# A change to a kernel

A Trainium2 kernel in raw Bass. Each change is traced through the code before it is run; then its result is given, and at the end why.

## The inputs

From the reference program:

~~~python
kernel_name = 'mk_recurrent_d1_jaxref_r8_f1a464'
_drawn_inputs = setup_inputs
def setup_inputs(seed: int=0):
    np.random.seed(seed)
    _w = jnp.asarray
    def _L0_attn_setup():
        import jax, jax.numpy as jnp
        import numpy as np
        HIDDEN = 256
        HEADS = 16
        HEAD_DIM = HIDDEN // HEADS
        NEG = -10000000000.0
        key = jax.random.key(seed)
        k1, k2, k3 = jax.random.split(key, 3)
        x = jax.random.normal(k1, (2, 256, HIDDEN), dtype=jnp.float32)
        w_qkv = jax.random.normal(k2, (HIDDEN, 3 * HIDDEN), dtype=jnp.float32) / np.sqrt(HIDDEN)
        w_out = jax.random.normal(k3, (HIDDEN, HIDDEN), dtype=jnp.float32) / np.sqrt(HIDDEN)
        return {'x': x, 'w_qkv': w_qkv, 'w_out': w_out}
    _L0_attn_in = _L0_attn_setup()
    def _L0_ffn_setup():
        import jax, jax.numpy as jnp
        import numpy as np
        N_BLOCKS = 6
        DIM = 256
        HIDDEN = 4 * DIM
        LN_EPS = 1e-05
        W_SCALE = 0.02
        def _block(x, w1, b1, w2, b2):
            h = jax.nn.gelu(jnp.einsum('bsd,hd->bsh', x, w1) + b1, approximate=False)
            return jnp.einsum('bsh,dh->bsd', h, w2) + b2 + x
        def _layernorm(x, g, b):
            mu = jnp.mean(x, axis=-1, keepdims=True)
            var = jnp.mean(jnp.square(x - mu), axis=-1, keepdims=True)
            return (x - mu) * jax.lax.rsqrt(var + LN_EPS) * g + b
        key = jax.random.key(seed)
        ks = jax.random.split(key, 4)
        x = jax.random.normal(ks[0], (4, 256, DIM), dtype=jnp.float32)
        W1 = jax.random.normal(ks[1], (N_BLOCKS, HIDDEN, DIM), dtype=jnp.float32) * W_SCALE
        B1 = jnp.zeros((N_BLOCKS, HIDDEN), dtype=jnp.float32)
        W2 = jax.random.normal(ks[2], (N_BLOCKS, DIM, HIDDEN), dtype=jnp.float32) * W_SCALE
        B2 = jnp.zeros((N_BLOCKS, DIM), dtype=jnp.float32)
        LN_G = jnp.ones((N_BLOCKS - 1, DIM), dtype=jnp.float32)
        LN_B = jnp.zeros((N_BLOCKS - 1, DIM), dtype=jnp.float32)
        return {'x': x, 'W1': W1, 'B1': B1, 'W2': W2, 'B2': B2, 'LN_G': LN_G, 'LN_B': LN_B}
    _L0_ffn_in = _L0_ffn_setup()
    _d = {'L0_attn_x': _L0_attn_in['x'], 'L0_attn_w_qkv': _L0_attn_in['w_qkv'], 'L0_attn_w_out': _L0_attn_in['w_out'], 'L0_ffn_W1': _L0_ffn_in['W1'], 'L0_ffn_B1': _L0_ffn_in['B1'], 'L0_ffn_W2': _L0_ffn_in['W2'], 'L0_ffn_B2': _L0_ffn_in['B2'], 'L0_ffn_LN_G': _L0_ffn_in['LN_G'], 'L0_ffn_LN_B': _L0_ffn_in['LN_B']}
    _x0 = _d['L0_attn_x']
    _d['L0_attn_x'] = jax.random.normal(jax.random.fold_in(jax.random.key(seed), 1), (4, 1024, 256), dtype=_x0.dtype)
    del _x0
    return _d
def setup_inputs(seed=0):
    import zlib
    import numpy as np
    out = dict(_drawn_inputs(seed))
    spreads = {'L0_ffn_B1': (0.0, 0.8),
     'L0_ffn_B2': (0.0, 0.363),
     'L0_ffn_LN_G': (1.0, 0.568),
     'L0_ffn_LN_B': (0.0, 0.443)}
    factors = {}
    for name, (base, spread) in spreads.items():
        noise = np.random.default_rng([zlib.crc32(name.encode()), seed]).standard_normal(out[name].shape)
        drawn = base * np.exp(spread * noise) if base else spread * noise
        out[name] = jnp.asarray(drawn.astype(out[name].dtype))
    for name, factor in factors.items():
        out[name] = (out[name] * factor).astype(out[name].dtype)
    return out
~~~

## The kernel

This version passes the check below. Parts that the changes do not touch are left out, as marked.

~~~python
from contextlib import ExitStack
import concourse.bass as bass
from concourse import mybir
F32 = mybir.dt.float32
F32R = mybir.dt.float32r
BF16 = mybir.dt.bfloat16
ALU = mybir.AluOpType
ACT = mybir.ActivationFunctionType
AX_X = mybir.AxisListType.X
P = 128
BATCH, SEQ, DIM = 4, 1024, 256
TOK = BATCH * SEQ
HEADS, HD = 16, 16
HALVES = DIM // P
GT = 512
TILES = GT // P
GROUPS = TOK // GT
PAIRS = GROUPS // 2
BLOCKS = 6
HID = 4 * DIM
CH = HID // P
EPS = 1e-5
HG = 4
QT = SEQ // P
BANK = 512
PARTS = 2
STACK = 3 * HD
ROWS = STACK + PARTS
# ... lines 29 to 35 stand in the diff
NEG = -1.0e30
class Bufs:
    def __init__(self, nc, ctx):
        self.nc, self.ctx = nc, ctx
    def sb(self, name, shape, dt=F32):
        return self.ctx.enter_context(self.nc.sbuf_tensor(name, shape, dt))
    def ps(self, name, shape, dt=F32):
        return self.ctx.enter_context(self.nc.psum_tensor(name, shape, dt))
    def sem(self, name):
        return self.ctx.enter_context(self.nc.semaphore(name))
def max_pieces():
    pieces = []
    for qt in range(QT):
        for half in range(1 + qt // HG):
            keys = min(P * (qt + 1) - BANK * half, BANK)
            columns = min(BANK // keys, PAIR)
            pieces += [(qt, half, c, columns, keys) for c in range(0, PAIR, columns)]
    return pieces
PIECES = max_pieces()
NP = len(PIECES)
TURN_AFTER = 4
STORES = 2 * PARTS * 16
def lay_out_stacks(sp, scratch, ones, n, laid):
    bt, hg = divmod(n, HG)
    for to, src, order in ((scratch["sq"], scratch["q"], (0, 0, 1)), (scratch["sk"], scratch["k"], (0, 1, 0))):
        for side in range(2):
            first = HG * HD * hg + PAIR * HD * side
            for r, part in enumerate(order):
                rows = src[first:first + PAIR * HD, part, SEQ * bt:SEQ * (bt + 1)].rearrange("(c d) n -> d c n", d=HD)
                sp.dma_start(to[n, SIDE * side + r * HD:SIDE * side + (r + 1) * HD, :, :], rows).then_inc(laid, 16)
    for side in range(2):
        to = scratch["sk"][n, SIDE * side + STACK:SIDE * side + ROWS, :, :].rearrange("a c (t q) -> a (c t) q", q=P)
        sp.dma_start(to, ones[:].broadcast_to([PARTS, PAIR * QT, P])).then_inc(laid, 16)
LAYING = 2 * 2 * 3 + 2
def load_stacks(sp, scratch, to_q, to_k, n, loaded):
    for to, src in ((to_q, scratch["sq"]), (to_k, scratch["sk"])):
        for side in range(2):
            rows = slice(SIDE * side, SIDE * side + ROWS)
# ... lines 74 to 81 stand in the diff
        s.q, s.k = stack_views(keep["mq"]), stack_views(keep["mk"])
        s.apart = None
        s.causal, s.ident = keep["causal"], keep["ident"]
        s.unused = b.sb("x_unused", [P, 2, 2, BANK], BF16)
        s.mx = [b.sb(f"x_mx{u}", [P, 2, HG, QT]) for u in range(2)]
        s.nm = b.sb("x_nm", [P, PARTS, HG * QT])
        s.nmt = b.sb("x_nmt", [PARTS * HG * QT, P])
        s.loaded = [b.sem(f"x_loaded{u}") for u in range(2)]
        s.done, s.maxed = b.sem("x_done"), b.sem("x_maxed")
        s.chain, s.nm_ready, s.stored = b.sem("x_chain"), b.sem("x_nm_ready"), b.sem("x_stored")
        s.visits = []
        for m in range(N_GROUPS):
            for p in range(NP):
                s.visits.append((m, p))
                if m and p == TURN_AFTER:
                    s.visits.append((m - 1, NP))
        s.visits.append((N_GROUPS - 1, NP))
        s.at = {visit: i for i, visit in enumerate(s.visits)}
    def of_side(s, m, side):
        return s.apart[m % 2] if side and m < AHEAD else s.q[m % 2]
    def load(s, sp, m):
        if m >= 2:
            sp.wait_ge(s.done, s.at[m - 2, NP - 1] + 1)
        for side in range(2):
            rows = slice(SIDE * side, SIDE * side + STACK)
            sp.dma_start(s.of_side(m, side)[rows, :, :].bitcast(F32), s.scratch["sq"][m, rows, :, :]).then_inc(s.loaded[m % 2], 16)
            sp.dma_start(s.k[m % 2][rows, :, :].bitcast(F32), s.scratch["sk"][m, rows, :, :]).then_inc(s.loaded[m % 2], 16)
    def store(s, sp, m):
        sp.wait_ge(s.maxed, 2 * s.at[m, NP] + 2)
        for part in range(PARTS):
            for side in range(2):
                first = part * HG * QT + side * PAIR * QT
                row = SIDE * side + STACK + part
                to = s.scratch["sq"][m, row:row + 1, :, :].rearrange("a c (t q) -> a (c t) q", q=P)
                sp.dma_start(to, s.nmt[first:first + PAIR * QT, :]).then_inc(s.stored, 16)
    def pe_visit(s, pe, s_ps, v, whole):
        m, p = s.visits[v]
        if p == NP:
            pe.wait_ge(s.nm_ready, m + 1)
            pe.wait_ge(s.maxed, 2 * v)
            s.nc.tensor.transpose(s_ps[0:PARTS * HG * QT, 0, 0:P], s.nm[:].rearrange("p a m -> p (a m)"), s.ident[:]).then_inc(s.done, 1)
            return
        if p == 0:
            pe.wait_ge(s.loaded[m % 2], LOADS * 16 * (m // 2 + 1))
        qt, half, first, columns, keys = PIECES[p]
        for c in range(columns):
            for side in range(2):
                if c == 0 and v:
                    pe.wait_ge(s.maxed, 2 * v - 1 + side)
                rows = slice(0, P) if whole else slice(SIDE * side, SIDE * side + STACK)
# ... lines 132 to 134 left out
    def dve_visit(s, dve, s_ps, v):
        m, p = s.visits[v]
        dve.wait_ge(s.done, v + 1)
        if p == NP:
            if m:
                dve.wait_ge(s.stored, STORES * m)
            s.nc.vector.tensor_copy(s.nmt[:], s_ps[0:PARTS * HG * QT, 0, 0:P]).then_inc(s.maxed, 2)
            return
        qt, half, first, columns, keys = PIECES[p]
        mx = s.mx[m % 2]
        if qt // HG != half:
            s.nc.vector.reduce_max(mx[:, half, first::PAIR, qt], s_ps[:, :, 0:keys], AX_X).then_inc(s.maxed, 2)
        else:
            for side in range(2):
                for c in range(columns):
                    h = PAIR * side + first + c
                    i = s.nc.vector.tensor_tensor_reduce(s.unused[:, v % 2, side, c * keys:(c + 1) * keys], s_ps[:, side, c * keys:(c + 1) * keys],
                                                         s.causal[:, BANK - keys:BANK], 1.0, NEG, ALU.add, ALU.max, mx[:, half, h:h + 1, qt])
# ... lines 153 to 155 left out
    def dve_negate(s, dve, m, step):
        mx, nc = s.mx[m % 2], s.nc
        flat = mx[:, 0, :, :].rearrange("p h t -> p (h t)")
        if step == 0:
            dve.wait_ge(s.maxed, 2 * s.at[m, NP - 1] + 2)
            nc.vector.tensor_tensor(mx[:, 0, :, QT // 2:QT], mx[:, 0, :, QT // 2:QT], mx[:, 1, :, QT // 2:QT], ALU.max).then_inc(s.chain, 1)
        elif step == 1:
# ... lines 163 to 167 left out
def weight_piece(sp, keep, w1t, w2t, i, g, loaded):
    w1v = w1t.rearrange("i (c p) h -> i p c h", p=P)
    sp.dma_start(keep["raw1"][g % 2][:], w1v[i][:, :, P * g:P * (g + 1)]).then_inc(loaded[g % 2], 16)
    sp.dma_start(keep["raw2"][g % 2][:], w2t[i, P * g:P * (g + 1), :]).then_inc(loaded[g % 2], 16)
def split_piece(nc, dve, keep, par, g, high, high_count):
    cols = slice(P * g, P * (g + 1))
    w1h, w1l, w2h, w2l = (keep[n][par] for n in ("w1h", "w1l", "w2h", "w2l"))
    raw1, raw2 = keep["raw1"][g % 2], keep["raw2"][g % 2]
    nc.vector.tensor_copy(w1h[:, :, cols], raw1[:])
    nc.vector.tensor_copy(w2h[:, g, :], raw2[:]).then_inc(high, 1)
# ... lines 178 to 185 stand in the diff
        w_raw = b.sb("p_w_raw", [P, HALVES, 3 * DIM])
# ... lines 187 to 195 stand in the diff
        rstd = [b.sb(f"p_rstd{u}", [P, TILES]) for u in range(2)]
        tr_ps = b.ps("p_tr_ps", [P, HALVES, GT])
        qk_ps = [b.ps(f"p_qk_ps{m}", [P, GT]) for m in range(4)]
# ... lines 199 to 212 stand in the diff
        block = ctx.enter_context(nc.Block())
        @block.sync
        def _(sp):
            xg = x.rearrange("(g j p) d -> g p j d", p=P, j=TILES)
            def load_x(g):
                sp.dma_start(xres[:, TILES * g:TILES * (g + 1), :], xg[g]).then_inc(x_loaded[g], 16)
            load_x(0)
            sp.dma_start(w_raw[:], wqkv.rearrange("(c p) n -> p c n", p=P)).then_inc(w_loaded, 16)
            load_x(1)
            for g in range(2):
# ... lines 223 to 245 stand in the diff
            nc.gpsimd.memset(keep["mhalf"][:], -0.5).then_inc(half_ready, 1)
            nc.gpsimd.memset(keep["causal"][:], 0.0).then_inc(half_ready, 1)
            nc.gpsimd.memset(keep["ones"][:], 1.0)
            pool.wait_ge(ident_ready, 1)
            nc.gpsimd.affine_select(out=ident[:], in_=ident[:], compare_op=ALU.not_equal, fill=1.0,
                                    base=0, pattern=[[-1, P]], channel_multiplier=1).then_inc(ident_ready, 1)
            pool.wait_ge(half_ready, 2)
            diagonal = keep["causal"][:, BANK - P:BANK]
# ... lines 254 to 260 stand in the diff
        @block.vector
        def _(dve):
            def statistics(g):
                u = g % 2
                dve.wait_ge(x_loaded[g], 16)
                for j in range(TILES):
                    i = nc.vector.bn_stats(stats[u][:, j, :], xres[:, TILES * g + j, :])
                i.then_inc(stats_done, 1)
                dve.wait_ge(stats_done, g + 1)
                for j in range(TILES):
# ... lines 271 to 273 left out
                nc.vector.tensor_scalar(var[u][:], mv[u][:, :, 1], EPS, None, ALU.add).then_inc(var_ready, 1)
            def norm(g):
                u = g % 2
                dve.wait_ge(rstd_ready, g + 1)
                for j in range(TILES):
                    i = nc.vector.tensor_scalar(xres[:, TILES * g + j, :], xres[:, TILES * g + j, :], mv[u][:, j, 0:1],
# ... lines 280 to 286 left out
            def split_low(g, m):
                to = part[g % 2][m]
# ... lines 289 to 299 left out
            for g in range(GROUPS):
                if g + 1 < GROUPS:
# ... lines 302 to 304 left out
                if g + 2 < GROUPS:
                    statistics(g + 2)
                if g + 1 < GROUPS:
# ... lines 308 to 313 left out
        def _(act):
            def high(g):
# ... lines 316 to 318 left out
                nc.scalar.activation(gth[g % 2][:], tr_ps[:], ACT.Copy).then_inc(high_done, 1)
            def part0(g, m):
                act.wait_ge(qk_done, 4 * g + m + 1)
                if g >= 2:
                    act.wait_ge(part_stored[g % 2][m], 16 * (g // 2))
                nc.scalar.activation(part[g % 2][m][:, 0, :], qk_ps[m][:], ACT.Copy,
                                     scale=0.25 if m < 2 else 1.0).then_inc(part0_done, 1)
            high(0)
            for g in range(GROUPS):
                part0(g, 0)
                part0(g, 1)
                if g + 1 < GROUPS:
                    high(g + 1)
                part0(g, 2)
# ... lines 333 to 342 stand in the diff
            def transpose(g):
                pe.wait_ge(normed, g + 1)
                if g:
                    pe.wait_ge(low_done, g)
                for c in range(HALVES):
                    for j in range(TILES):
                        i = nc.tensor.transpose(tr_ps[:, c, j * P:(j + 1) * P], xres[:, TILES * g + j, c * P:(c + 1) * P], ident[:])
# ... lines 350 to 352 left out
            for g in range(GROUPS):
                u = g % 2
                pe.wait_ge(low_done, g + 1)
                for m in range(4):
                    if m == 2 and g + 1 < GROUPS:
# ... lines 358 to 360 left out
                    cols = slice(P * m, P * m + P)
# ... lines 362 to 367 left out
                if g:
                    pe.wait_ge(v_copied, g)
                for j in range(TILES):
                    for c in range(HALVES):
                        for t, w in ((gth, wh), (gth, wl), (gtl, wh)):
                            first = c == 0 and t is gth and w is wh
                            i = nc.tensor.matmul(v_ps[:, j, :], t[u][:, c, j * P:(j + 1) * P],
                                                 w[:, c, 2 * DIM:3 * DIM], start=(first and j % 2 == 0),
                                                 stop=(c == HALVES - 1 and t is gtl), skip_group_check=True)
                i.then_inc(v_done, 1)
def mlp(nc, w1t, w2t, b1, b2, ln_g, ln_b, scratch, keep, search):
    xres, ident = keep["xres"], keep["ident"]
    sq, sk = stack_views(keep["sq"]), stack_views(keep["sk"])
    w1h, w1l, w2h, w2l = (keep[n] for n in ("w1h", "w1l", "w2h", "w2l"))
    SLOTS = BLOCKS * GROUPS
    CHUNKS = CH * SLOTS
    LAST = GROUPS * (BLOCKS - 1)
    NORMED = LAST
    with ExitStack() as ctx:
        b = Bufs(nc, ctx)
        b1s = [b.sb(f"m_b1s{u}", [P, CH]) for u in range(2)]
        b2s = [b.sb(f"m_b2s{u}", [P, 1, DIM]) for u in range(2)]
        lng = [b.sb(f"m_lng{u}", [P, 1, DIM]) for u in range(2)]
        lnb = [b.sb(f"m_lnb{u}", [P, 1, DIM]) for u in range(2)]
        xth = [b.sb(f"m_xth{u}", [P, HALVES, GT], F32R) for u in range(2)]
        xtl = [b.sb(f"m_xtl{u}", [P, HALVES, GT], F32R) for u in range(2)]
        hid = [b.sb(f"m_hid{k}", [P, GT]) for k in range(2)]
        hidh = [b.sb(f"m_hidh{k}", [P, GT], F32R) for k in range(4)]
        hidl = [b.sb(f"m_hidl{k}", [P, GT], F32R) for k in range(4)]
        stats = b.sb("m_stats", [P, TILES, 6])
        mv = b.sb("m_mv", [P, TILES, 2])
        var = b.sb("m_var", [P, TILES])
        rstd = b.sb("m_rstd", [P, TILES])
        h_ps = [b.ps(f"m_h_ps{k}", [P, GT]) for k in range(2)]
        y_ps = b.ps("m_y_ps", [P, TILES, DIM])
        tr_ps = b.ps("m_tr_ps", [P, HALVES, GT])
        s_ps = b.ps("m_s_ps", [P, 2, BANK])
        raw_loaded = [b.sem(f"m_raw_loaded{u}") for u in range(2)]
        bias_loaded = [b.sem(f"m_bias_loaded{u}") for u in range(2)]
        ln_loaded = [b.sem(f"m_ln_loaded{u}") for u in range(2)]
        w_high, w_split = b.sem("m_w_high"), b.sem("m_w_split")
        w1_done, gelu_done, low_done = b.sem("m_w1_done"), b.sem("m_gelu_done"), b.sem("m_low_done")
        w2_done, y_added, b2_added = b.sem("m_w2_done"), b.sem("m_y_added"), b.sem("m_b2_added")
        stats_done, mean_done, var_ready = b.sem("m_stats_done"), b.sem("m_mean_done"), b.sem("m_var_ready")
        rstd_ready, scaled, x_ready = b.sem("m_rstd_ready"), b.sem("m_scaled"), b.sem("m_x_ready")
# ... lines 413 to 422 stand in the diff
        @block.sync
        def _(sp):
            def load_bias(i):
                sp.dma_start(b1s[i % 2][:], b1[i]).then_inc(bias_loaded[i % 2], 16)
                sp.dma_start(b2s[i % 2][:, 0, :], b2[i:i + 1, :].broadcast_to([P, DIM])).then_inc(bias_loaded[i % 2], 16)
            def load_ln(i):
# ... lines 429 to 440 stand in the diff
                    sp.wait_ge(w_split, t - 1)
                if t < LAST:
                    weight_piece(sp, keep, w1t, w2t, i + 1, g, raw_loaded)
                if g == 1 and t < LAST:
                    if i >= 2:
                        sp.wait_ge(x_ready, GROUPS * (i - 1))
                    load_ln(i)
# ... lines 448 to 453 stand in the diff
                    sp.wait_ge(keep["laid"], N_GROUPS * LAYING * 16)
                for m in range(N_GROUPS):
                    if SLOT_OF.get(search.at[m, NP]) == t - 1:
                        search.store(sp, m)
# ... lines 458 to 474 stand in the diff
                i, g = divmod(t, GROUPS)
                xx = xres[:, TILES * g:TILES * (g + 1), :]
                if g == 0:
                    pool.wait_ge(bias_loaded[i % 2], 32 * (i // 2 + 1))
                pool.wait_ge(y_added, 2 * (t + 1))
                nc.gpsimd.tensor_tensor(xx, xx, b2s[i % 2][:].broadcast_to([P, TILES, DIM]), ALU.add).then_inc(b2_added, 1)
# ... lines 481 to 486 stand in the diff
            def high(t):
                act.wait_ge(transposed, t + 1)
                nc.scalar.activation(xth[t % 2][:], tr_ps[:], ACT.Copy).then_inc(xth_done, 1)
            high(0)
            for n in range(CHUNKS):
                t, k = divmod(n, CH)
                i, g = divmod(t, GROUPS)
# ... lines 494 to 502 left out
                if k == 3 and t + 1 < SLOTS:
                    high(t + 1)
        @block.vector
        def _(dve):
# ... lines 507 to 509 left out
            def add_y(t, half):
                dve.wait_ge(w2_done, 2 * (CH * t + CH - 1) + 1 + half)
                xx = xres[:, TILES * (t % GROUPS) + 2 * half:TILES * (t % GROUPS) + 2 * half + 2, :]
                nc.vector.tensor_tensor(xx, y_ps[:, 2 * half:2 * half + 2, :], xx, ALU.add).then_inc(y_added, 1)
            def epilogue(t, k):
                xx = xres[:, TILES * (t % GROUPS):TILES * (t % GROUPS) + TILES, :]
# ... lines 516 to 530 left out
                elif k == 4:
                    dve.wait_ge(mean_done, t + 1)
                    nc.vector.tensor_scalar(var[:], mv[:, :, 1], EPS, None, ALU.add).then_inc(var_ready, 1)
                elif k == 5:
                    par = t // GROUPS % 2
                    if t % GROUPS == 0:
                        dve.wait_ge(ln_loaded[par], 32 * (t // (2 * GROUPS) + 1))
# ... lines 538 to 566 left out
        def _(pe):
            def turn(t):
                if t >= GROUPS:
                    pe.wait_ge(x_ready, t - GROUPS + 1)
# ... lines 571 to 577 left out
            def up(n):
                t, k = divmod(n, CH)
                i, g = divmod(t, GROUPS)
                if k == 0:
                    pe.wait_ge(xtl_done, t + 1)
                    if g == 0 and i:
                        pe.wait_ge(w_split, GROUPS * i)
# ... lines 585 to 614 left out
def attention_steps():
    def part(kt, col=0):
# ... lines 617 to 622 left out
STEPS = attention_steps()
NS = len(STEPS)
FOURS = 3
NU = 2 * NS
LAST_STEP = [FOURS, NS - 1]
# ... lines 628 to 632 left out
def attend(nc, x, wout, scratch, keep, search):
    od = scratch["o"]
    ALL = NS * N_GROUPS
    VISITS = range(search.at[AHEAD, 0], len(search.visits))
    AT = {}
    for v in VISITS:
        AT.setdefault(NS * (N_GROUPS - 2) * (v - VISITS[0]) // len(VISITS), []).append(v)
    with ExitStack() as ctx:
        b = Bufs(nc, ctx)
        qs, ks = stack_views(keep["sq"]), stack_views(keep["sk"])
        va = keep["va"]
        prob = [b.sb(f"a_prob{u}", [P, HG, BANK]) for u in range(BUFS)]
        oout = [b.sb(f"a_oout{u}", [P, SEQ]) for u in range(2)]
# ... lines 646 to 648 left out
        st_done, exp_done, masked, av_done = b.sem("a_st_done"), b.sem("a_exp_done"), b.sem("a_masked"), b.sem("a_av_done")
        o_copied = b.sem("a_o_copied")
        o_stored = [b.sem(f"a_o_stored{u}") for u in range(2)]
        block = ctx.enter_context(nc.Block())
        @block.sync
        def _(sp):
            def store_o(n):
                bt, hg = divmod(n, HG)
                sp.wait_ge(o_copied, 2 * n + 2)
# ... lines 658 to 667 stand in the diff
                    m, p = search.visits[v]
                    if p == NP:
                        search.store(sp, m)
# ... lines 671 to 693 stand in the diff
        def _(pool):
            for at in range(ALL):
                n, step = divmod(at, NS)
                for i, col in enumerate(DIAGONALS[step]):
                    if i == 0:
                        pool.wait_ge(exp_done, NU * n + 2 * step + 2)
# ... lines 700 to 705 stand in the diff
            for at in range(ALL):
                n, step = divmod(at, NS)
                for u in range(2):
                    act.wait_ge(st_done, NU * n + 2 * step + u + 1)
                    if u == 0 and at >= BUFS:
                        act.wait_ge(av_done, at - BUFS + 1)
                    by_side = prob[at % BUFS][:].rearrange("p (s c) n -> p s c n", s=2)
                    if step == FOURS:
                        to, scores = by_side[:, :, :, BANK // 2 * u:BANK // 2 * (u + 1)], st_ps[u][:].rearrange("p s (c n) -> p s c n", c=PAIR)
# ... lines 715 to 718 left out
        def _(dve):
            def copy_o(n, half):
                dve.wait_ge(av_done, NS * n + LAST_STEP[half] + 1)
# ... lines 722 to 724 left out
            for at in range(ALL + LATE + 1):
                for half in range(2):
                    n, left = divmod(at - LATE - LAST_STEP[half], NS)
                    if left == 0 and 0 <= n < N_GROUPS:
                        copy_o(n, half)
                for v in AT.get(at, ()):
                    search.dve_visit(dve, s_ps, v)
                    if v == VISITS[-2]:
                        for step in range(3):
                            search.dve_negate(dve, N_GROUPS - 1, step)
        @block.tensor
        def _(pe):
            def scores(n, step, u):
                U = NU * n + 2 * step + u
# ... lines 739 to 742 left out
                four = step == FOURS
                for _, kt, lo, hi, col in STEPS[step][u:u + 1] if four else STEPS[step]:
                    for c in range(PAIR) if four else (u,):
                        for side in range(2):
                            rows = slice(SIDE * side, SIDE * side + ROWS)
                            first = BANK // 2 * c if four else col
                            i = nc.tensor.matmul(st_ps[u][:, side, first:first + hi - lo], ks[n % 2][rows, c, kt * P:(kt + 1) * P],
                                                 qs[n % 2][rows, c, lo:hi], start=True, stop=True)
                i.then_inc(st_done, 1)
            def values(at):
                n, step = divmod(at, NS)
                if DIAGONALS[step]:
                    pe.wait_ge(masked, SELECTS * n + sum(len(d) for d in DIAGONALS[:step + 1]))
# ... lines 756 to 762 stand in the diff
                    last = LAST_KEYS[half]
                    for j in range(HG):
                        i = nc.tensor.matmul(o_ps[half][2 * HD * j:2 * HD * (j + 1), lo - BANK * half:hi - BANK * half], va[n % 2][:, kt, j, :],
                                             prob[at % BUFS][:, j, col:col + hi - lo], start=(kt == 0), stop=(kt == last), skip_group_check=True)
                i.then_inc(av_done, 1)
            for at in range(ALL + LATE + 1):
                n, step = divmod(at, NS)
                if at < ALL:
                    scores(n, step, 0)
                if 0 <= at - LATE < ALL:
                    values(at - LATE)
                if at < ALL:
# ... lines 775 to 783 stand in the diff
    R = HD + 1
    with ExitStack() as ctx:
        b = Bufs(nc, ctx)
        wo_raw, w_loaded = keep["wo"], keep["wo_loaded"]
        ot, loaded = keep["ot"], keep["ot_loaded"]
        woh = b.sb("c_woh", [P, HALVES, DIM], F32R)
        wol = b.sb("c_wol", [P, HALVES, DIM], F32R)
        gate = [b.sb(f"c_gate{s}", [P, DIM]) for s in range(S)]
        inv = [b.sb(f"c_inv{s}", [P, HEADS, 1]) for s in range(S)]
        on = [b.sb(f"c_on{s}", [P, HEADS, HD]) for s in range(S)]
        onh = [b.sb(f"c_onh{s}", [P, HALVES, P], F32R) for s in range(S)]
        onl = [b.sb(f"c_onl{s}", [P, HALVES, P], F32R) for s in range(S)]
        res = [keep["va"][c // 2][:, QT // 2 * (c % 2):QT // 2 * (c % 2 + 1), :, :].rearrange("p t h d -> p (t h d)").rearrange("p (t n) -> p t n", t=2)
               for c in range(S // 2)]
        t_ps = [b.ps(f"c_t_ps{u}", [P, HEADS, R]) for u in range(2)]
        b_ps = [b.ps(f"c_b_ps{u}", [P, HALVES, P]) for u in range(2)]
        s_ps = [b.ps(f"c_s_ps{u}", [P, DIM]) for u in range(2)]
        w_high, w_split = b.sem("c_w_high"), b.sem("c_w_split")
        heads_done, inv_done, divided, back_done = b.sem("c_heads_done"), b.sem("c_inv_done"), b.sem("c_divided"), b.sem("c_back_done")
        high_done, low_done, proj_done = b.sem("c_high_done"), b.sem("c_low_done"), b.sem("c_proj_done")
        gated, mixed, added = b.sem("c_gated"), b.sem("c_mixed"), b.sem("c_added")
        stored = [b.sem(f"c_stored{c}") for c in range(S // 2)]
        block = ctx.enter_context(nc.Block())
        def steps(eng, lags, body):
            deepest = max(lags)
            def step(q, r):
# ... lines 810 to 815 left out
            for r in range(S):
                step(0, r)
            with eng.Fori(1, N // S) as q:
                for r in range(S):
                    step(q, r)
            for r in range(deepest):
                step(N // S, r)
        @block.sync
        def _(sp):
            def body(k, i, s, nth):
# ... lines 826 to 832 stand in the diff
            steps(sp, (0, S - 1), body)
            for c in range(S // 2):
                sp.wait_ge(stored[c], 16 * (N // S + 1))
        @block.gpsimd
        def _(pool):
            pool.sem_inc(added, S)
            def body(k, i, s, nth):
# ... lines 840 to 846 stand in the diff
            act.preload_act_table(ACT.Silu)
            for c in range(S // 2):
                act.sem_inc(stored[c], 16)
            def body(k, i, s, nth):
                if k == 0:
                    act.wait_ge(mixed, i + 1)
                    nc.scalar.activation(gate[s][:], keep["xres"][:, bass.ds(i, 1), :].squeeze(1), ACT.Silu).then_inc(gated, 1)
                else:
                    act.wait_ge(back_done, i + 1)
                    act.wait_ge(proj_done, i + 1)
                    nc.scalar.activation(onh[s][:], b_ps[s % 2][:], ACT.Copy).then_inc(high_done, 1)
            steps(act, (0, 1), body)
        @block.vector
        def _(dve):
# ... lines 861 to 867 left out
            def body(k, i, s, nth):
                if k == 0:
                    dve.wait_ge(heads_done, i + 1)
                    nc.vector.reciprocal(inv[s][:], t_ps[s % 2][:, :, HD:HD + 1]).then_inc(inv_done, 1)
                    dve.wait_ge(inv_done, i + 1)
                    nc.vector.tensor_tensor(on[s][:], t_ps[s % 2][:, :, 0:HD], inv[s][:].broadcast_to([P, HEADS, HD]),
# ... lines 874 to 877 left out
                else:
                    dve.wait_ge(proj_done, i + S + 1)
                    dve.wait_ge(gated, i + 1)
                    dve.wait_ge(stored[s // 2], 16 * nth)
# ... lines 882 to 884 left out
        def _(pe):
            pe.sem_inc(proj_done, S)
            pe.wait_ge(w_split, 1)
# ... lines 888 to 894 stand in the diff
                                                ident[0:HG * R, 0:HG * R])
                    n.then_inc(heads_done, 1)
                elif k == 1:
                    pe.wait_ge(divided, i + 3)
                    pe.wait_ge(low_done, i + 1)
                    for c in range(HALVES):
                        n = nc.tensor.transpose(b_ps[u][:, c, :], on[s][:, c * P // HD:(c + 1) * P // HD, :].rearrange("p h d -> p (h d)"), ident[:])
# ... lines 902 to 909 left out
                    n.then_inc(proj_done, 1)
            steps(pe, (0, 1, 2), body)
def gated_block(nc, x, wqkv, wout, w1t, b1, w2t, b2, ln_g, ln_b, out):
# ... lines 913 to 925 stand in the diff
            "ones": b.sb("ones", [PARTS, 1, P]),
# ... lines 927 to 936 stand in the diff
            b = Bufs(nc, inner)
            keep |= {
                "w1h": [shared[0][:].rearrange("p (c n) -> p c n", c=HALVES), b.sb("w1h1", [P, HALVES, HID], F32R)],
                "w1l": [shared[1][:].rearrange("p (c n) -> p c n", c=HALVES), b.sb("w1l1", [P, HALVES, HID], F32R)],
                "w2h": [shared[2][:].rearrange("p (c n) -> p c n", c=CH), b.sb("w2h1", [P, CH, DIM], F32R)],
                "w2l": [shared[3][:].rearrange("p (c n) -> p c n", c=CH), b.sb("w2l1", [P, CH, DIM], F32R)],
                "raw1": [b.sb(f"raw1{u}", [P, HALVES, P]) for u in range(2)],
# ... lines 944 to 960 stand in the diff
    from concourse.bass_utils import run_bass_kernel_spmd
    nc = bacc.Bacc("TRN2", target_bir_lowering=False, num_devices=1)
    arrays = {
        "x": np.asarray(L0_attn_x).reshape(TOK, DIM),
# ... lines 965 to 967 left out
        "b1": np.asarray(L0_ffn_B1).reshape(BLOCKS, CH, P).transpose(0, 2, 1),
# ... lines 969 to 974 left out
    args = [nc.dram_tensor(k, v.shape, mybir.dt.from_np(v.dtype), kind="ExternalInput").ap() for k, v in arrays.items()]
    out = nc.dram_tensor("out", [TOK, DIM], F32, kind="ExternalOutput").ap()
    gated_block(nc, *args, out)
    r = run_bass_kernel_spmd(nc, [arrays], core_ids=[0])
    return r.results[0]["out"].reshape(BATCH, SEQ, DIM)
~~~

## The check

Each version is built for the chip and then run in the instruction-level simulator with its race detector on. The run must end, and the outputs must be finite and agree with the reference within bounds. A version can fail by a data race, a semaphore race, a deadlock, NaN or inf, wrong values, a read of memory that it has not written, or a refusal by the build. The simulator fills memory that was never written with NaN and refuses most reads of bytes that still belong to an earlier tile.

## Change 1, to the kernel above

~~~diff
--- before.py
+++ after.py
@@ -29,7 +29,7 @@
 SIDE = P // 2
 PAIR = 2
 N_GROUPS = BATCH * HG
-AHEAD = 10
+AHEAD = 11
 LOADS = 4
 OUT_DMAS = HG
 OT = 4
@@ -74,8 +74,13 @@
             sp.dma_start(to[rows, :, :].bitcast(F32), src[n, rows, :, :]).then_inc(loaded, 16)
 def stack_views(tensors):
     return [t[:].rearrange("p (c n) -> p c n", n=SEQ) for t in tensors]
-def load_values(sp, scratch, keep, n):
-    sp.dma_start(keep["va"][n % 2][:], scratch["v"][n].rearrange("p t (h d) -> p t h d", h=HG)).then_inc(keep["v_loaded"][n % 2], 16)
+def load_values(sp, scratch, keep, bt):
+    sp.dma_start(keep["vb"][(AHEAD + bt) % 2], scratch["v"][bt]).then_inc(keep["v_loaded"][bt % 2], 16)
+def augment(nc, pool, keep, n):
+    bt, hg = divmod(n, HG)
+    pool.wait_ge(keep["v_loaded"][bt % 2], 16 * (bt // 2 + 1))
+    values = keep["vb"][(AHEAD + bt) % 2][:, :, HG * HD * hg:HG * HD * (hg + 1)].rearrange("p t (h d) -> p t h d", d=HD)
+    nc.gpsimd.tensor_copy(keep["va"][n % 2][:, :, :, 0:HD], values).then_inc(keep["v_ready"], 1)
 class MaxSearch:
     def __init__(s, nc, b, scratch, keep):
         s.nc, s.scratch = nc, scratch
@@ -178,8 +183,13 @@
     dve.wait_ge(high, high_count)
     nc.vector.tensor_tensor(w1l[:, :, cols], raw1[:], w1h[:, :, cols].bitcast(F32), ALU.subtract)
     return nc.vector.tensor_tensor(w2l[:, g, :], raw2[:], w2h[:, g, :].bitcast(F32), ALU.subtract)
+def part_tile(keep, u, m):
+    v = m % 2
+    return keep["mq" if m < 2 else "mk"][u][:, PARTS * GT * v:PARTS * GT * (v + 1)].rearrange("p (a n) -> p a n", a=PARTS)
+def store_part(sp, scratch, keep, g, m):
+    rows = scratch["q" if m < 2 else "k"][P * (m % 2):P * (m % 2) + P]
+    sp.dma_start(rows[:, :, GT * g:GT * (g + 1)], part_tile(keep, g % 2, m).bitcast(F32)).then_inc(keep["part_stored"][g % 2][m], 16)
 def project(nc, x, wqkv, w1t, w2t, scratch, keep):
-    qd, kd, vd = scratch["q"], scratch["k"], scratch["v"]
     xres, ident = keep["xres"], keep["ident"]
     with ExitStack() as ctx:
         b = Bufs(nc, ctx)
@@ -187,9 +197,8 @@
         wh, wl = (keep[n][1][:, :, 0:3 * DIM] for n in ("w1h", "w1l"))
         gth = [b.sb(f"p_gth{u}", [P, HALVES, GT], F32R) for u in range(2)]
         gtl = [b.sb(f"p_gtl{u}", [P, HALVES, GT], F32R) for u in range(2)]
-        part = [[keep[n][u][:, PARTS * GT * v:PARTS * GT * (v + 1)].rearrange("p (a n) -> p a n", a=PARTS)
-                 for n in ("mq", "mk") for v in range(2)] for u in range(2)]
-        vout = [b.sb(f"p_vout{u}", [P, TILES, HEADS, 2 * HD]) for u in range(2)]
+        part = [[part_tile(keep, u, m) for m in range(4)] for u in range(2)]
+        vout = [b.sb(f"p_vout{u}", [P, TILES, DIM]) for u in range(2)]
         stats = [b.sb(f"p_stats{u}", [P, TILES, 6]) for u in range(2)]
         mv = [b.sb(f"p_mv{u}", [P, TILES, 2]) for u in range(2)]
         var = [b.sb(f"p_var{u}", [P, TILES]) for u in range(2)]
@@ -199,14 +208,13 @@
         v_ps = b.ps("p_v_ps", [P, TILES, DIM])
         w_loaded, w_high, w_split = b.sem("p_w_loaded"), b.sem("p_w_high"), b.sem("p_w_split")
         x_loaded = [b.sem(f"p_x_loaded{g}") for g in range(GROUPS)]
-        ones_ready = b.sem("p_ones_ready")
         stats_done, mean_done, var_ready = b.sem("p_stats_done"), b.sem("p_mean_done"), b.sem("p_var_ready")
         rstd_ready, normed = b.sem("p_rstd_ready"), b.sem("p_normed")
         transposed, high_done, low_done = b.sem("p_transposed"), b.sem("p_high_done"), b.sem("p_low_done")
         qk_done, part0_done, part1_done = b.sem("p_qk_done"), b.sem("p_part0_done"), b.sem("p_part1_done")
-        part_stored = [[b.sem(f"p_part_stored{u}{m}") for m in range(4)] for u in range(2)]
+        part_stored = keep["part_stored"]
+        v_stored = [b.sem(f"p_v_stored{u}") for u in range(2)]
         v_done, v_copied = b.sem("p_v_done"), b.sem("p_v_copied")
-        v_stored = [b.sem(f"p_v_stored{u}") for u in range(2)]
         ident_ready, half_ready = b.sem("p_ident_ready"), b.sem("p_half_ready")
         piece_loaded = [b.sem(f"p_piece_loaded{u}") for u in range(2)]
         piece_high, piece_split = b.sem("p_piece_high"), b.sem("p_piece_split")
@@ -223,23 +231,22 @@
                 weight_piece(sp, keep, w1t, w2t, 0, g, piece_loaded)
             for g in range(2, GROUPS):
                 load_x(g)
-            for g in range(GROUPS):
+            def store_values(g):
+                first = TILES * (g % 2)
+                sp.dma_start(scratch["v"][g // 2, :, first:first + TILES, :], vout[g % 2][:]).then_inc(v_stored[g % 2], 16)
+            for g in range(GROUPS - 1):
                 for m in range(4):
                     sp.wait_ge(part1_done, 4 * g + m + 1)
-                    rows = (qd if m < 2 else kd)[P * (m % 2):P * (m % 2) + P]
-                    sp.dma_start(rows[:, :, GT * g:GT * (g + 1)], part[g % 2][m].bitcast(F32)).then_inc(part_stored[g % 2][m], 16)
+                    store_part(sp, scratch, keep, g, m)
                 sp.wait_ge(v_copied, g + 1)
-                bt, first = g // 2, TILES * (g % 2)
-                for hg in range(HG):
-                    values = vout[g % 2][:, :, HG * hg:HG * (hg + 1), :].rearrange("p j h d -> p j (h d)")
-                    sp.dma_start(vd[HG * bt + hg, :, first:first + TILES, :], values).then_inc(v_stored[g % 2], 16)
+                store_values(g)
                 if g + 2 < GROUPS:
                     sp.wait_ge(piece_split, g + 1)
                     weight_piece(sp, keep, w1t, w2t, 0, g + 2, piece_loaded)
+            sp.wait_ge(v_copied, GROUPS)
+            store_values(GROUPS - 1)
             for u in range(2):
-                sp.wait_ge(v_stored[u], 16 * HG * PAIRS)
-                for m in range(4):
-                    sp.wait_ge(part_stored[u][m], 16 * PAIRS)
+                sp.wait_ge(v_stored[u], 16 * PAIRS)
         @block.gpsimd
         def _(pool):
             nc.gpsimd.memset(ident[:], 0.0).then_inc(ident_ready, 1)
@@ -254,7 +261,7 @@
             nc.gpsimd.affine_select(out=diagonal, in_=diagonal, compare_op=ALU.is_ge, fill=NEG,
                                     base=0, pattern=[[-1, P]], channel_multiplier=1).then_inc(half_ready, 1)
             for u in range(2):
-                nc.gpsimd.memset(vout[u][:, :, :, HD:2 * HD], 1.0).then_inc(ones_ready, 1)
+                nc.gpsimd.memset(keep["va"][u][:, :, :, HD:2 * HD], 1.0)
             for g in range(GROUPS):
                 pool.wait_ge(var_ready, g + 1)
                 nc.gpsimd.tensor_tensor(rstd[g % 2][:], var[g % 2][:], keep["mhalf"][:], ALU.pow).then_inc(rstd_ready, 1)
@@ -333,10 +340,8 @@
                 part0(g, 3)
                 act.wait_ge(v_done, g + 1)
                 if g >= 2:
-                    act.wait_ge(v_stored[g % 2], 16 * HG * (g // 2))
-                if g < 2:
-                    act.wait_ge(ones_ready, g + 1)
-                nc.scalar.activation(vout[g % 2][:, :, :, 0:HD], v_ps[:].rearrange("p j (h d) -> p j h d", d=HD), ACT.Copy).then_inc(v_copied, 1)
+                    act.wait_ge(v_stored[g % 2], 16 * (g // 2))
+                nc.scalar.activation(vout[g % 2][:], v_ps[:], ACT.Copy).then_inc(v_copied, 1)
         @block.tensor
         def _(pe):
             pe.wait_ge(ident_ready, 2)
@@ -413,10 +418,11 @@
         transposed, xth_done, xtl_done = b.sem("m_transposed"), b.sem("m_xth_done"), b.sem("m_xtl_done")
         cleared = b.sem("m_cleared")
         VISITS = search.at[AHEAD, 0]
+        FROM = 3
         AT = {}
         for v in range(VISITS):
-            slot, place = divmod(2 * v, 9)
-            AT.setdefault(CH * (1 + slot) + (1, 4, 4, 5, 5, 6, 6, 7, 7)[place], []).append(v)
+            n = 6 * (SLOTS - FROM) * v // VISITS
+            AT.setdefault(CH * (FROM + n // 6) + 1 + n % 6, []).append(v)
         SLOT_OF = {v: n // CH for n, visits in AT.items() for v in visits}
         assert max(SLOT_OF.values()) < SLOTS
         block = ctx.enter_context(nc.Block())
@@ -429,12 +435,10 @@
                 sp.dma_start(lng[i % 2][:, 0, :], ln_g[i:i + 1, :].broadcast_to([P, DIM])).then_inc(ln_loaded[i % 2], 16)
                 sp.dma_start(lnb[i % 2][:, 0, :], ln_b[i:i + 1, :].broadcast_to([P, DIM])).then_inc(ln_loaded[i % 2], 16)
             load_bias(0)
+            for m in range(4):
+                store_part(sp, scratch, keep, GROUPS - 1, m)
             for n in range(2):
                 lay_out_stacks(sp, scratch, keep["ones"], n, keep["laid"])
-            sp.wait_ge(keep["laid"], 2 * LAYING * 16)
-            sp.wait_ge(cleared, 6)
-            for m in range(2):
-                search.load(sp, m)
             for t in range(SLOTS + 1):
                 i, g = divmod(t, GROUPS)
                 if t >= 2 and t < LAST:
@@ -448,6 +452,14 @@
                     if i >= 1:
                         sp.wait_ge(b2_added, GROUPS * i)
                     load_bias(i + 1)
+                if t == 1:
+                    sp.wait_ge(keep["laid"], 2 * LAYING * 16)
+                    sp.wait_ge(cleared, 6)
+                    for m in range(2):
+                        search.load(sp, m)
+                if t + 2 == N_GROUPS - HG:
+                    for m in range(4):
+                        sp.wait_ge(keep["part_stored"][1][m], 16 * PAIRS)
                 if t + 2 < N_GROUPS:
                     lay_out_stacks(sp, scratch, keep["ones"], t + 2, keep["laid"])
                 if t == N_GROUPS:
@@ -458,17 +470,20 @@
                     if SLOT_OF.get(search.at[m, NP - 1]) == t - 1:
                         sp.wait_ge(keep["laid"], (min(t + 2, N_GROUPS - 1) + 1) * LAYING * 16)
                         search.load(sp, m + 2)
+                        if m == AHEAD - 2:
+                            load_values(sp, scratch, keep, 0)
                 if t == LAST + 2:
                     sp.wait_ge(w2_done, 2 * CH * LAST)
                     for n in range(2):
                         sp.wait_ge(search.stored, STORES * (n + 1))
                         load_stacks(sp, scratch, sq[n], sk[n], n, keep["qk_loaded"][n])
-                        load_values(sp, scratch, keep, n)
             for n in range(2):
                 sp.wait_ge(keep["qk_loaded"][n], LOADS * 16)
-                sp.wait_ge(keep["v_loaded"][n], 16)
         @block.gpsimd
         def _(pool):
+            for u in range(2):
+                for m in range(4):
+                    pool.wait_ge(keep["part_stored"][u][m], 16 * PAIRS)
             for stack in (*search.q, *search.apart, *search.k):
                 nc.gpsimd.memset(stack.bitcast(F32), 0.0).then_inc(cleared, 1)
             for t in range(SLOTS):
@@ -481,6 +496,8 @@
                 if t < NORMED:
                     pool.wait_ge(var_ready, t + 1)
                     nc.gpsimd.tensor_tensor(rstd[:], var[:], keep["mhalf"][:], ALU.pow).then_inc(rstd_ready, 1)
+            for n in range(2):
+                augment(nc, pool, keep, n)
         @block.scalar
         def _(act):
             act.preload_act_table(ACT.Gelu)
@@ -658,10 +675,7 @@
                 for j in range(HG):
                     sp.dma_start(od[hg, j, :, SEQ * bt:SEQ * (bt + 1)],
                                  oout[n % 2][2 * HD * j:2 * HD * j + HD + 1, :]).then_inc(o_stored[n % 2], 16)
-            def load_rows(n):
-                tokens = slice(TOK // N_GROUPS * n, TOK // N_GROUPS * (n + 1))
-                tiles = slice(QT // HG * n, QT // HG * (n + 1))
-                sp.dma_start(keep["x"][:, tiles, :], x[tokens, :].rearrange("(t p) d -> p t d", p=P)).then_inc(keep["rows_loaded"], 16)
+            load_values(sp, scratch, keep, 1)
             for at in range(ALL):
                 n, step = divmod(at, NS)
                 for v in AT.get(at - 1, ()):
@@ -671,23 +685,22 @@
                     if p == NP - 1 and m + 2 < N_GROUPS:
                         search.load(sp, m + 2)
                 if step == 0:
-                    load_rows(n)
                     if n and n + 1 < N_GROUPS:
                         sp.wait_ge(st_done, NU * n)
                         sp.wait_ge(search.stored, STORES * (n + 2))
                         load_stacks(sp, scratch, qs[(n + 1) % 2], ks[(n + 1) % 2], n + 1, keep["qk_loaded"][(n + 1) % 2])
                 if step == 3 and n:
-                    sp.wait_ge(av_done, NS * n)
-                    if n + 1 < N_GROUPS:
-                        load_values(sp, scratch, keep, n + 1)
                     store_o(n - 1)
+                    bt = n // HG + 1
+                    if n % HG == 0 and 2 <= bt < BATCH:
+                        sp.wait_ge(keep["v_ready"], n)
+                        load_values(sp, scratch, keep, bt)
             for u in range(2):
                 sp.wait_ge(o_stored[u], 16 * OUT_DMAS * (HG // 2))
             sp.dma_start(keep["wo"][:], wout.rearrange("(c p) n -> p c n", p=P)).then_inc(keep["wo_loaded"], 16)
             for c in range(OT):
-                load_pair(sp, od, keep, 2 * c, c)
+                load_pair(sp, x, od, keep, 2 * c, c)
             store_o(N_GROUPS - 1)
-            sp.wait_ge(keep["rows_loaded"], 16 * N_GROUPS)
             for u in range(2):
                 sp.wait_ge(o_stored[u], 16 * OUT_DMAS * (N_GROUPS // 2))
         @block.gpsimd
@@ -700,6 +713,9 @@
                     diag = prob[at % BUFS][:, :, col:col + P]
                     nc.gpsimd.affine_select(out=diag, in_=diag, compare_op=ALU.is_ge, fill=0.0, base=0,
                                             pattern=[[0, HG], [1, P]], channel_multiplier=-1).then_inc(masked, 1)
+                if step == 5 and n and n + 1 < N_GROUPS:
+                    pool.wait_ge(av_done, NS * n)
+                    augment(nc, pool, keep, n + 1)
         @block.scalar
         def _(act):
             act.preload_act_table(ACT.Exp)
@@ -756,7 +772,7 @@
                 else:
                     pe.wait_ge(exp_done, NU * n + 2 * step + 2)
                 if step == 0:
-                    pe.wait_ge(keep["v_loaded"][n % 2], 16 * (n // 2 + 1))
+                    pe.wait_ge(keep["v_ready"], n + 1)
                 for half, kt, lo, hi, col in STEPS[step]:
                     if kt == 0 and n:
                         pe.wait_ge(o_copied, 2 * n + half - 1)
@@ -775,9 +791,10 @@
                     scores(n, step, 1)
                 for v in AT.get(at, ()):
                     search.pe_visit(pe, s_ps, v, False)
-def load_pair(sp, od, keep, i, c):
+def load_pair(sp, x, od, keep, i, c):
     sp.dma_start(keep["ot"][c][:], od[:, :, :, bass.ds(P * i, 2 * P)].rearrange("h j r n -> (j r) h n")).then_inc(keep["ot_loaded"][c], 16)
-def combine(nc, out, scratch, keep):
+    sp.dma_start(keep["xt"][c][:], x[bass.ds(P * i, 2 * P), :].rearrange("(t p) d -> p t d", p=P)).then_inc(keep["ot_loaded"][c], 16)
+def combine(nc, x, out, scratch, keep):
     od, ident = scratch["o"], keep["ident"]
     N = TOK // P
     S = 2 * OT
@@ -826,7 +843,7 @@
                 c = s // 2
                 if k == 0 and s % 2 == 0 and not (isinstance(i, int) and i < S):
                     sp.wait_ge(added, i + 2)
-                    load_pair(sp, od, keep, i, c)
+                    load_pair(sp, x, od, keep, i, c)
                 if k == 1 and s % 2 == 1:
                     sp.wait_ge(added, i + S + 1)
                     sp.dma_start(out[bass.ds(P * i - P, 2 * P), :].rearrange("(t p) d -> p t d", p=P), res[c]).then_inc(stored[c], 16)
@@ -840,7 +857,7 @@
                 pool.wait_ge(mixed, i + S + 1)
                 c, t = s // 2, s % 2
                 nc.gpsimd.tensor_tensor(res[c][:, t, :], res[c][:, t, :],
-                                        keep["x"][:, bass.ds(i, 1), :].squeeze(1), ALU.add).then_inc(added, 1)
+                                        keep["xt"][c][:, t, :], ALU.add).then_inc(added, 1)
             steps(pool, (0,), body)
         @block.scalar
         def _(act):
@@ -888,7 +905,7 @@
             def body(k, i, s, nth):
                 u = s % 2
                 if k == 0:
-                    pe.wait_ge(loaded[s // 2], 16 * nth)
+                    pe.wait_ge(loaded[s // 2], 32 * nth)
                     pe.wait_ge(divided, i + 1)
                     for h in range(HG):
                         n = nc.tensor.transpose(t_ps[u][:, h * HG:(h + 1) * HG, :], ot[s // 2][:, h, s % 2 * P:(s % 2 + 1) * P],
@@ -913,13 +930,14 @@
     scratch = {
         "q": nc.dram_tensor("q_parts", [DIM, PARTS, TOK], F32, kind="Internal").ap(),
         "k": nc.dram_tensor("k_parts", [DIM, PARTS, TOK], F32, kind="Internal").ap(),
-        "v": nc.dram_tensor("values", [N_GROUPS, P, QT, HG * 2 * HD], F32, kind="Internal").ap(),
+        "v": nc.dram_tensor("values", [BATCH, P, QT, DIM], F32, kind="Internal").ap(),
         "sq": nc.dram_tensor("q_stacks", [N_GROUPS, P, PAIR, SEQ], F32, kind="Internal").ap(),
         "sk": nc.dram_tensor("k_stacks", [N_GROUPS, P, PAIR, SEQ], F32, kind="Internal").ap(),
         "o": nc.dram_tensor("attention_t", [HG, HG, HD + 1, TOK], F32, kind="Internal").ap(),
     }
     with ExitStack() as ctx:
         b = Bufs(nc, ctx)
+        apart = [b.sb(f"apart{u}", [P, PAIR * SEQ], F32R) for u in range(2)]
         shared = [b.sb(f"shared{n}", [P, HALVES * HID], F32R) for n in range(4)]
         keep = {
             "ident": b.sb("ident", [P, P]), "mhalf": b.sb("mhalf", [P, TILES]), "causal": b.sb("causal", [P, BANK]),
@@ -927,10 +945,12 @@
             "sq": shared[0:2], "sk": shared[2:4],
             "mq": [b.sb(f"mq{u}", [P, PAIR * SEQ], F32R) for u in range(2)],
             "mk": [b.sb(f"mk{u}", [P, PAIR * SEQ], F32R) for u in range(2)],
+            "vb": [v[:].rearrange("p (t n) -> p t n", n=DIM).bitcast(F32) for v in apart],
             "va": [b.sb(f"va{u}", [P, QT, HG, 2 * HD]) for u in range(2)],
             "xres": b.sb("xres", [P, TOK // P, DIM]),
             "qk_loaded": [b.sem(f"qk_loaded{u}") for u in range(2)], "ones_loaded": b.sem("ones_loaded"),
-            "v_loaded": [b.sem(f"v_loaded{u}") for u in range(2)], "laid": b.sem("laid"),
+            "v_loaded": [b.sem(f"v_loaded{u}") for u in range(2)], "laid": b.sem("laid"), "v_ready": b.sem("v_ready"),
+            "part_stored": [[b.sem(f"part_stored{u}{m}") for m in range(4)] for u in range(2)],
         }
         search = MaxSearch(nc, b, scratch, keep)
         with ExitStack() as inner:
@@ -944,17 +964,17 @@
                 "raw2": [b.sb(f"raw2{u}", [P, DIM]) for u in range(2)],
             }
             project(nc, x, wqkv, w1t, w2t, scratch, keep)
-            search.apart = stack_views([b.sb(f"x_apart{u}", [P, PAIR * SEQ], F32R) for u in range(2)])
+            search.apart = stack_views(apart)
             mlp(nc, w1t, w2t, b1, b2, ln_g, ln_b, scratch, keep, search)
         b = Bufs(nc, ctx)
-        keep |= {"x": b.sb("x_rows", [P, TOK // P, DIM]), "rows_loaded": b.sem("rows_loaded")}
         keep |= {
             "wo": b.sb("wo_raw", [P, HALVES, DIM]), "wo_loaded": b.sem("wo_loaded"),
             "ot": [b.sb(f"ot{c}", [HG * (HD + 1), HG, 2 * P]) for c in range(OT)],
+            "xt": [b.sb(f"xt{c}", [P, 2, DIM]) for c in range(OT)],
             "ot_loaded": [b.sem(f"ot_loaded{c}") for c in range(OT)],
         }
         attend(nc, x, wout, scratch, keep, search)
-        combine(nc, out, scratch, keep)
+        combine(nc, x, out, scratch, keep)
 def kernel(L0_attn_x, L0_attn_w_qkv, L0_attn_w_out, L0_ffn_W1, L0_ffn_B1, L0_ffn_W2, L0_ffn_B2, L0_ffn_LN_G, L0_ffn_LN_B):
     import numpy as np
     import concourse.bacc as bacc
~~~

### Trace

1. The diff, in order.
- `AHEAD` goes from 10 to 11, which moves the MLP/attention split of search visits and the users of `apart`.
- `load_values` loads a whole batch into `vb`. `augment` copies one head group into `va` on Pool and increments `v_ready`.
- `part_tile` and `store_part` move the part stores. The stores for g=7 go to `mlp`, and `part_stored` moves into `keep`.
- `vout` becomes [P,4,256], `v_stored` counts 16 per g, `ones_ready` goes, and Pool writes the ones into `va`.
- In `mlp`, visits start at slot 3, the first two `search.load` calls move to t==1, `part_stored` waits appear on SP and Pool, and two `augment` calls end Pool's stream.
- In `attend`, the row loads and an `av_done` wait go. The batch loads of bt=2 and bt=3 wait on `v_ready`, Pool augments at step 5, and PE waits on `v_ready`.
- `load_pair` also fills `xt`, and PE waits for 32 per pair.
- Scratch `v` is [4,P,8,256], `apart` is allocated outside, and `x_rows` is replaced by four `xt`.

2. Part stores. GROUPS is 8 and PAIRS is 4. Does anything overwrite or read a part before its store lands? In `project`, `part0` for g=6 waits 48 on set 0 and for g=7 waits 48 on set 1, so stores g=0..5 have landed. Stores g=6 and g=7 are covered in `mlp`: Pool waits 64 on all eight semaphores before the memsets of `mq`/`mk`. SP issues g=7 first, before any wait, so Pool is not stuck. The `q`/`k` rows of batch 3 are read from n=12, issued at t=10. There SP waits 64 on set 1, and set 0 is covered through `cleared` 6, met at t==1. Closed.

3. `laid`. LAYING = 2*2*3+2 = 14 DMAs, 224 counts per group. Before the change, groups 0 and 1 were issued and `sp.wait_ge(keep["laid"], 2 * LAYING * 16)` stood before the loop: 448 issued, 448 awaited. Is that still exact?
- Before the loop: groups 0 and 1 are issued (448), with no wait.
- t=0: `if t + 2 < N_GROUPS: lay_out_stacks(sp, scratch, keep["ones"], t + 2, keep["laid"])` issues group 2 on the same semaphore. Issued total is 672.
- t=1: the wait asks for 448, then `search.load` runs for m=0 and m=1, reading `scratch["sq"][m]` and `scratch["sk"][m]`.
So 42 DMAs can be in flight while the wait asks for the value of 28.

4. Does another line order group 2 after groups 0 and 1? The waits printed before that point are on other semaphores. `cleared` 6 follows `part_stored`, which says nothing about stacks. The bias and weight loads await no stack. One queue gives no completion order: the Trainium skill's DMA page states that completion is not FIFO per issuing engine, and that a wait on a shared semaphore can pass before an earlier DMA has landed because a later one fills the count. Group 2's increments can therefore stand in for missing ones of groups 0 and 1, and the load would read stack rows not yet landed.

5. Are the other `laid` waits exact? In turn t the later load asks for `(min(t + 2, N_GROUPS - 1) + 1) * LAYING * 16`. Group t+2 has just been issued, so t=7 has 10 groups issued and awaits 10. From t=13 on it asks for all 16. These count everything issued; only the moved wait does not.

6. Visit schedule. Pieces per qt are 1,1,2,2,3,3,4,4, so NP=20. VISITS = 11*20+10 = 230. n = 270*v//230: v=0 gives slot 3, v=115 gives n=135 and slot 25, v=229 gives n=268 and slot 47, below 48. The assertion holds, with at most one visit per n.

7. `apart` as `vb`. bt=0 takes index 11%2=1, last used by m=9. `search.load(11)` first waits for m=9's last piece, and the value load follows that wait. Load 11 puts both sides in `q[1]`, whose last reader is also m=9. bt=1 takes index 0, used by m=10, whose pieces all lie in `mlp`; the load comes in the next block. n=4 loads bt=2 after `v_ready` 4 (augments 0..3), and n=8 loads bt=3 after 8. Each old buffer has been read by then.

8. `augment`. The two at the end of `mlp` bring `v_ready` to 2; n=1..14 at step 5 add augments 2..15. Could step 5 be missing? The causal area per head is 4608 columns at no more than 512 a step, so at least nine steps exist. The wait `av_done` >= NS*n covers group n-1, the last reader of that `va` slot. Masks needed by groups below n precede it on Pool, so no cycle appears. The ones in columns 16..31 are written in `project`, and augment writes only 0..15. The SBUF-to-SBUF fp32 copy is legal on Pool.

9. `vout` and `v`. Stores go to [g//2, :, 4*(g%2):+4]. Act for g=2 waits 16 and for g=7 waits 48; SP ends at 64. The shapes [P,4,256] agree.

10. `xt`. Pair c gets two DMAs of 16, matching 32*nth. Pool reads `xt` after `mixed`, behind PE's wait. A reload waits `added` >= i+2, which with the initial 8 means tiles through i-7 are added, exactly the old pair. Closed.

11. Space. The `mlp` peak keeps the same 16 KiB of `apart`, only moved. `project` gains 16 KiB and loses 8 KiB of `vout`, about 195 KiB by the printed allocations. `attend` trades 32 KiB of `x_rows` for 8 KiB. No refusal is indicated.

12. Weighing. The value path, part stores and `xt` path close. The moved wait of 448 with 672 issued does not: different increments can meet it. It stands in the program order on every schedule, early in `mlp`. Its consequence, a DRAM read of stack rows still being written, would be the same fault seen as a data race; the count itself makes a semaphore race the likelier first report.

Verdict before the run: it fails with a semaphore race (chance of passing: 10 in 100).

### Result

The version failed with a semaphore race.

~~~text
SemaphoreRace: SP (I-1185) waits for semaphore $105 laid >= 448, which can be met by SP (I-1134) (incremented it to 16), SP (I-1135) (incremented it to 32), SP (I-1136) (incremented it to 48), SP (I-1137) (incremented it to 64), SP (I-1138) (incremented it to 80), SP (I-1139) (incremented it to 96), SP (I-1140) (incremented it to 112), SP (I-1141) (incremented it to 128), SP (I-1142) (incremented it to 144), SP (I-1143) (incremented it to 160), SP (I-1144) (incremented it to 176), SP (I-1145) (incremented it to 192), SP (I-1146) (incremented it to 208), SP (I-1147) (incremented it to 224), SP (I-1148) (incremented it to 240), SP (I-1149) (incremented it to 256), SP (I-1150) (incremented it to 272), SP (I-1151) (incremented it to 288), SP (I-1152) (incremented it to 304), SP (I-1153) (incremented it to 320), SP (I-1154) (incremented it to 336), SP (I-1155) (incremented it to 352), SP (I-1
~~~

## Trying a fix

Steps 3 and 4 already found this. `$105 laid >= 448` is SP's wait (I-1185) at `t == 1`; the increments listed from I-1134 onward, cut off after I-1155, are SP's layout DMAs. Counting all 672 issued, `3 * LAYING * 16`, makes the wait exact and keeps the loads there.

~~~diff
--- before.py
+++ after.py
@@ -454,5 +454,5 @@
                     load_bias(i + 1)
                 if t == 1:
-                    sp.wait_ge(keep["laid"], 2 * LAYING * 16)
+                    sp.wait_ge(keep["laid"], 3 * LAYING * 16)
                     sp.wait_ge(cleared, 6)
                     for m in range(2):
~~~

At `t == 1` groups 0, 1 and 2 are issued and group 3 comes after the wait in program order, so 672 needs all 42 DMAs and nothing uncounted can help. Group 2 was issued in the previous turn without any dependence on the loads, so no deadlock appears. The later `laid` waits already count every issued group. What remains is a second fault hidden behind this early one, perhaps in `augment`, `vb` reuse or left-out lines; the counts recounted there hold. Chance of passing: 82 in 100.

The patched version passed the check.

The run confirms that the awaited count was the only fault the check meets; the patched version was not run on a chip. The patch cures it: at `t == 1` all 42 layout DMAs issued so far must have landed. It keeps the moved loads and gives up only that they, and what SP issues after them, may start before group 2 is laid out. The printed later `laid` waits already count every issued group, so no other place needs mending.

## Why change 1 failed

The deciding rule is on the Trainium skill's DMA page: completion is not FIFO per issuing engine, and DMAs in flight that share a semaphore can fill each other's count. Group 2's increments are ordered neither after the wait nor after the increments it counts. Before the change, only groups 0 and 1 had been issued at that wait, so its count was full.

A chip is exposed too: `search.load` for m=0 and m=1 may read stack rows that have not landed, though the wait on `cleared` that follows may give them time to land (inferred; not run).

The trace in hindsight. The forecast before the first run was right. Steps 3 and 4 decided it. Step 8 bounded the number of steps by area, because the body of `attention_steps` is left out, and step 11 gave the total for `project` without showing its sum and left out that `apart` now stays allocated in `attend` as well, which takes back 16 of the 24 KiB saved there.

To carry over. When a wait on a semaphore shared by many DMAs is moved past further issues on it, recount what has been issued at the new place; the awaited value must be the full count there, unless every increment left out is ordered after the increments that the wait counts.
